# Layer-1 routed experts: row gathers run twelve tiles ahead on reused semaphores, with the tensor-engine loop unrolled

A Trainium2 kernel in raw Bass, reviewed for correctness before it was run.

## The reference

~~~python
import numpy as np
import jax
import jax.numpy as jnp
def _softmax(x, axis=-1):
    return jax.nn.softmax(x, axis=axis)
def _gelu(x):
    return jax.nn.gelu(x, approximate=True)
def _silu(x):
    return jax.nn.silu(x)
def _sigmoid(x):
    return jax.nn.sigmoid(x)
def _layernorm(x, axis=-1, eps=1e-05):
    m = jnp.mean(x, axis=axis, keepdims=True)
    v = jnp.var(x, axis=axis, keepdims=True)
    return (x - m) / jnp.sqrt(v + eps)
def _scatter_add(tgt, idx, src, axis=0):
    return tgt.at[idx].add(src)
def _segment_sum(src, seg, n):
    return jax.ops.segment_sum(src, seg, n)
kernel_name = 'mk_adaln_d2_jaxref_r8_d7e0b1'
def setup_inputs(seed: int=0):
    np.random.seed(seed)
    _w = jnp.asarray
    def _L0_attn_setup():
        import jax, jax.numpy as jnp
        import numpy as np
        D_MODEL = 128
        N_HEADS = 16
        HEAD_DIM = D_MODEL // N_HEADS
        KV_LATENT = 32
        LN_EPS = 1e-05
        def apply_rope(x):
            b, h, t, d = x.shape
            half = d // 2
            pos = jnp.arange(t, dtype=x.dtype)[:, None]
            inv_freq = 1.0 / 10000.0 ** (jnp.arange(half, dtype=x.dtype) / half)
            angles = pos * inv_freq[None, :]
            sin = jnp.sin(angles)[None, None]
            cos = jnp.cos(angles)[None, None]
            x1, x2 = (x[..., :half], x[..., half:])
            return jnp.concatenate([x1 * cos - x2 * sin, x1 * sin + x2 * cos], axis=-1)
        key = jax.random.key(seed)
        ks = jax.random.split(key, 6)
        d, L = (D_MODEL, KV_LATENT)
        s = 1.0 / np.sqrt(d)
        sl = 1.0 / np.sqrt(L)
        return {'x': jax.random.normal(ks[0], (2, 256, d), dtype=jnp.float32), 'W_q': jax.random.uniform(ks[1], (d, d), jnp.float32, -s, s), 'W_dkv': jax.random.uniform(ks[2], (d, L), jnp.float32, -s, s), 'W_uk': jax.random.uniform(ks[3], (L, d), jnp.float32, -sl, sl), 'W_uv': jax.random.uniform(ks[4], (L, d), jnp.float32, -sl, sl), 'W_o': jax.random.uniform(ks[5], (d, d), jnp.float32, -s, s), 'ln_gamma': jnp.ones((L,), jnp.float32), 'ln_beta': jnp.zeros((L,), jnp.float32)}
    _L0_attn_in = _L0_attn_setup()
    def _L0_ffn_setup():
        import jax, jax.numpy as jnp
        import numpy as np
        B, T, D, FF, E, TOP_K = (8, 256, 128, 512, 8, 2)
        key = jax.random.key(seed)
        kx, kr, k1, k2 = jax.random.split(key, 4)
        x = jax.random.normal(kx, (B, T, D), dtype=jnp.float32)
        Wr = jax.random.normal(kr, (E, D), dtype=jnp.float32) * 0.02
        W1 = jax.random.normal(k1, (E, D, FF), dtype=jnp.float32) * 0.02
        W2 = jax.random.normal(k2, (E, FF, D), dtype=jnp.float32) * 0.02
        return {'x': x, 'Wr': Wr, 'W1': W1, 'W2': W2}
    _L0_ffn_in = _L0_ffn_setup()
    _L0_c = _w((lambda *s: np.random.randn(*s).astype(np.float32) * 0.05)(1, 128))
    _L0_wmod = _w((lambda *s: np.random.randn(*s).astype(np.float32) * 0.05)(128, 6 * 128) * 128 ** (-0.5))
    def _L1_attn_setup():
        import jax, jax.numpy as jnp
        import numpy as np
        B, S, E, H = (4, 256, 128, 16)
        HD = E // H
        key = jax.random.key(seed)
        k_x, k_q, k_k, k_v, k_o = jax.random.split(key, 5)
        scale = 0.02
        x = jax.random.normal(k_x, (B, S, E), dtype=jnp.float32)
        Wq = jax.random.normal(k_q, (H, HD, HD), dtype=jnp.float32) * scale
        Wk = jax.random.normal(k_k, (H, HD, HD), dtype=jnp.float32) * scale
        Wv = jax.random.normal(k_v, (H, HD, HD), dtype=jnp.float32) * scale
        Wo = jax.random.normal(k_o, (E, E), dtype=jnp.float32) * scale
        return {'x': x, 'Wq': Wq, 'Wk': Wk, 'Wv': Wv, 'Wo': Wo}
    _L1_attn_in = _L1_attn_setup()
    def _L1_ffn_setup():
        import jax, jax.numpy as jnp
        import numpy as np
        TOP_K = 2
        def _ffn(x, gw, uw, dw):
            return jax.nn.silu(x @ gw.T) * (x @ uw.T) @ dw.T
        key = jax.random.key(seed)
        ks = jax.random.split(key, 8)
        w = lambda k, shape: jax.random.normal(k, shape, jnp.float32) * 0.02
        return dict(x=jax.random.normal(ks[0], (4, 256, 128), jnp.float32), gate_w=w(ks[1], (8, 128)), expert_gate=w(ks[2], (8, 352, 128)), expert_up=w(ks[3], (8, 352, 128)), expert_down=w(ks[4], (8, 128, 352)), shared_gate=w(ks[5], (352, 128)), shared_up=w(ks[6], (352, 128)), shared_down=w(ks[7], (128, 352)))
    _L1_ffn_in = _L1_ffn_setup()
    _L1_c = _w((lambda *s: np.random.randn(*s).astype(np.float32) * 0.05)(1, 128))
    _L1_wmod = _w((lambda *s: np.random.randn(*s).astype(np.float32) * 0.05)(128, 6 * 128) * 128 ** (-0.5))
    _d = {'L0_attn_x': _L0_attn_in['x'], 'L0_attn_W_q': _L0_attn_in['W_q'], 'L0_attn_W_dkv': _L0_attn_in['W_dkv'], 'L0_attn_W_uk': _L0_attn_in['W_uk'], 'L0_attn_W_uv': _L0_attn_in['W_uv'], 'L0_attn_W_o': _L0_attn_in['W_o'], 'L0_attn_ln_gamma': _L0_attn_in['ln_gamma'], 'L0_attn_ln_beta': _L0_attn_in['ln_beta'], 'L0_ffn_Wr': _L0_ffn_in['Wr'], 'L0_ffn_W1': _L0_ffn_in['W1'], 'L0_ffn_W2': _L0_ffn_in['W2'], 'L0_c': _L0_c, 'L0_wmod': _L0_wmod, 'L1_attn_Wq': _L1_attn_in['Wq'], 'L1_attn_Wk': _L1_attn_in['Wk'], 'L1_attn_Wv': _L1_attn_in['Wv'], 'L1_attn_Wo': _L1_attn_in['Wo'], 'L1_ffn_gate_w': _L1_ffn_in['gate_w'], 'L1_ffn_expert_gate': _L1_ffn_in['expert_gate'], 'L1_ffn_expert_up': _L1_ffn_in['expert_up'], 'L1_ffn_expert_down': _L1_ffn_in['expert_down'], 'L1_ffn_shared_gate': _L1_ffn_in['shared_gate'], 'L1_ffn_shared_up': _L1_ffn_in['shared_up'], 'L1_ffn_shared_down': _L1_ffn_in['shared_down'], 'L1_c': _L1_c, 'L1_wmod': _L1_wmod}
    _x0 = _d['L0_attn_x']
    _d['L0_attn_x'] = jax.random.normal(jax.random.fold_in(jax.random.key(seed), 1), (1, 2048, 128), dtype=_x0.dtype)
    del _x0
    return _d
def reference(L0_attn_x, L0_attn_W_q, L0_attn_W_dkv, L0_attn_W_uk, L0_attn_W_uv, L0_attn_W_o, L0_attn_ln_gamma, L0_attn_ln_beta, L0_ffn_Wr, L0_ffn_W1, L0_ffn_W2, L0_c, L0_wmod, L1_attn_Wq, L1_attn_Wk, L1_attn_Wv, L1_attn_Wo, L1_ffn_gate_w, L1_ffn_expert_gate, L1_ffn_expert_up, L1_ffn_expert_down, L1_ffn_shared_gate, L1_ffn_shared_up, L1_ffn_shared_down, L1_c, L1_wmod):
    def _L0_attn_ref(x, W_q, W_dkv, W_uk, W_uv, W_o, ln_gamma, ln_beta):
        import jax, jax.numpy as jnp
        import numpy as np
        D_MODEL = 128
        N_HEADS = 16
        HEAD_DIM = D_MODEL // N_HEADS
        KV_LATENT = 32
        LN_EPS = 1e-05
        def apply_rope(x):
            b, h, t, d = x.shape
            half = d // 2
            pos = jnp.arange(t, dtype=x.dtype)[:, None]
            inv_freq = 1.0 / 10000.0 ** (jnp.arange(half, dtype=x.dtype) / half)
            angles = pos * inv_freq[None, :]
            sin = jnp.sin(angles)[None, None]
            cos = jnp.cos(angles)[None, None]
            x1, x2 = (x[..., :half], x[..., half:])
            return jnp.concatenate([x1 * cos - x2 * sin, x1 * sin + x2 * cos], axis=-1)
        b, t, _ = x.shape
        q = (x @ W_q).reshape(b, t, N_HEADS, HEAD_DIM).transpose(0, 2, 1, 3)
        lat = x @ W_dkv
        mu = jnp.mean(lat, axis=-1, keepdims=True)
        var = jnp.mean(jnp.square(lat - mu), axis=-1, keepdims=True)
        lat = (lat - mu) * jax.lax.rsqrt(var + LN_EPS) * ln_gamma + ln_beta
        k = (lat @ W_uk).reshape(b, t, N_HEADS, HEAD_DIM).transpose(0, 2, 1, 3)
        v = (lat @ W_uv).reshape(b, t, N_HEADS, HEAD_DIM).transpose(0, 2, 1, 3)
        q = apply_rope(q)
        k = apply_rope(k)
        scores = jnp.einsum('bhqd,bhkd->bhqk', q, k) / jnp.sqrt(jnp.float32(HEAD_DIM))
        causal = jnp.tril(jnp.ones((t, t), dtype=bool))
        scores = jnp.where(causal[None, None], scores, -jnp.inf)
        attn = jax.nn.softmax(scores, axis=-1)
        out = jnp.einsum('bhqk,bhkd->bhqd', attn, v)
        out = out.transpose(0, 2, 1, 3).reshape(b, t, D_MODEL)
        return out @ W_o
    def _L0_ffn_ref(x, Wr, W1, W2):
        import jax, jax.numpy as jnp
        import numpy as np
        B, T, D, FF, E, TOP_K = (8, 256, 128, 512, 8, 2)
        Bs, Ts, Ds = x.shape
        Ne = Wr.shape[0]
        xf = x.reshape(-1, Ds)
        N = xf.shape[0]
        logits = xf @ Wr.T
        topk_vals, topk_idx = jax.lax.top_k(logits, TOP_K)
        w = jax.nn.softmax(topk_vals.astype(jnp.float32), axis=-1).astype(x.dtype)
        idx_flat = topk_idx.reshape(-1)
        w_flat = w.reshape(-1)
        sort_idx = jnp.argsort(idx_flat)
        rev = sort_idx // TOP_K
        sw = w_flat[sort_idx]
        perm = xf[rev]
        S = perm.shape[0]
        chunks = perm.reshape(Ne, S // Ne, Ds)
        h = jax.nn.gelu(jnp.einsum('ecd,edf->ecf', chunks, W1), approximate=False)
        eo = jnp.einsum('ecf,efd->ecd', h, W2).reshape(S, Ds)
        out = jnp.zeros((N, Ds), dtype=x.dtype).at[rev].add(eo * sw[:, None])
        return out.reshape(Bs, Ts, Ds)
    def _L1_attn_ref(x, Wq, Wk, Wv, Wo):
        import jax, jax.numpy as jnp
        import numpy as np
        B, S, E, H = (4, 256, 128, 16)
        HD = E // H
        b, s, e = x.shape
        xh = x.reshape(b, s, H, HD)
        q = jnp.einsum('bshd,hde->bshe', xh, Wq)
        k = jnp.einsum('bshd,hde->bshe', xh, Wk)
        v = jnp.einsum('bshd,hde->bshe', xh, Wv)
        scores = jnp.einsum('bqhd,bkhd->bhqk', q, k) / jnp.sqrt(jnp.float32(HD))
        causal = jnp.tril(jnp.ones((s, s), dtype=bool))
        scores = jnp.where(causal, scores, jnp.float32(-jnp.inf))
        attn = jax.nn.softmax(scores.astype(jnp.float32), axis=-1)
        out = jnp.einsum('bhqk,bkhd->bqhd', attn, v)
        out = out.reshape(b, s, e)
        return jnp.einsum('bse,ef->bsf', out, Wo)
    def _L1_ffn_ref(x, gate_w, expert_gate, expert_up, expert_down, shared_gate, shared_up, shared_down):
        import jax, jax.numpy as jnp
        import numpy as np
        TOP_K = 2
        def _ffn(x, gw, uw, dw):
            return jax.nn.silu(x @ gw.T) * (x @ uw.T) @ dw.T
        B, S, H = x.shape
        xf = x.reshape(-1, H)
        T = xf.shape[0]
        E = expert_gate.shape[0]
        shared = _ffn(xf, shared_gate, shared_up, shared_down)
        logits = xf @ gate_w.T
        probs = jax.nn.softmax(logits, axis=-1)
        topw, topi = jax.lax.top_k(probs, TOP_K)
        topw = topw / (topw.sum(-1, keepdims=True) + 1e-20)
        comb = jnp.zeros((T, E), xf.dtype).at[jnp.arange(T)[:, None], topi].add(topw)
        def body(acc, ws):
            gw, uw, dw, wcol = ws
            return (acc + _ffn(xf, gw, uw, dw) * wcol[:, None], None)
        routed, _ = jax.lax.scan(body, jnp.zeros_like(xf), (expert_gate, expert_up, expert_down, comb.T))
        return (shared + routed).reshape(B, S, H)
    x = L0_attn_x
    mod = (_silu(L0_c) @ L0_wmod).reshape(L0_c.shape[0], 6, 1, -1)
    sa, ca, ga, sb, cb, gb = (mod[:, 0], mod[:, 1], mod[:, 2], mod[:, 3], mod[:, 4], mod[:, 5])
    ga = (2 * (ga >= 0) - 1) * jnp.maximum(jnp.abs(ga), 0.25)
    gb = (2 * (gb >= 0) - 1) * jnp.maximum(jnp.abs(gb), 0.25)
    h = _layernorm(x, axis=-1) * (1 + ca) + sa
    x = x + ga * _L0_attn_ref(h, L0_attn_W_q, L0_attn_W_dkv, L0_attn_W_uk, L0_attn_W_uv, L0_attn_W_o, L0_attn_ln_gamma, L0_attn_ln_beta)
    h = _layernorm(x, axis=-1) * (1 + cb) + sb
    x = x + gb * _L0_ffn_ref(h, L0_ffn_Wr, L0_ffn_W1, L0_ffn_W2)
    mod = (_silu(L1_c) @ L1_wmod).reshape(L1_c.shape[0], 6, 1, -1)
    sa, ca, ga, sb, cb, gb = (mod[:, 0], mod[:, 1], mod[:, 2], mod[:, 3], mod[:, 4], mod[:, 5])
    ga = (2 * (ga >= 0) - 1) * jnp.maximum(jnp.abs(ga), 0.25)
    gb = (2 * (gb >= 0) - 1) * jnp.maximum(jnp.abs(gb), 0.25)
    h = _layernorm(x, axis=-1) * (1 + ca) + sa
    x = x + ga * _L1_attn_ref(h, L1_attn_Wq, L1_attn_Wk, L1_attn_Wv, L1_attn_Wo)
    h = _layernorm(x, axis=-1) * (1 + cb) + sb
    x = x + gb * _L1_ffn_ref(h, L1_ffn_gate_w, L1_ffn_expert_gate, L1_ffn_expert_up, L1_ffn_expert_down, L1_ffn_shared_gate, L1_ffn_shared_up, L1_ffn_shared_down)
    return x
_drawn_inputs = setup_inputs
def setup_inputs(seed=0):
    import zlib
    import numpy as np
    out = dict(_drawn_inputs(seed))
    spreads = {'L0_attn_ln_gamma': (1.0, 0.6), 'L0_attn_ln_beta': (0.0, 0.738)}
    factors = {'L0_attn_W_q': 8.0,
     'L0_attn_W_dkv': 8.0,
     'L0_attn_W_uk': 8.0,
     'L0_attn_W_uv': 4.885,
     'L0_attn_W_o': 4.904,
     'L0_ffn_Wr': 6.791,
     'L0_ffn_W1': 6.01,
     'L0_ffn_W2': 5.942,
     'L0_c': 3.477,
     'L0_wmod': 3.538,
     'L1_attn_Wq': 47.84,
     'L1_attn_Wk': 49.045,
     'L1_attn_Wv': 8.0,
     'L1_attn_Wo': 8.0,
     'L1_ffn_gate_w': 8.0,
     'L1_ffn_expert_gate': 8.0,
     'L1_ffn_expert_up': 8.0,
     'L1_ffn_expert_down': 8.0,
     'L1_ffn_shared_gate': 8.0,
     'L1_ffn_shared_up': 8.0,
     'L1_ffn_shared_down': 8.0,
     'L1_c': 8.0,
     'L1_wmod': 8.0}
    for name, (base, spread) in spreads.items():
        noise = np.random.default_rng([zlib.crc32(name.encode()), seed]).standard_normal(out[name].shape)
        drawn = base * np.exp(spread * noise) if base else spread * noise
        out[name] = jnp.asarray(drawn.astype(out[name].dtype))
    for name, factor in factors.items():
        out[name] = (out[name] * factor).astype(out[name].dtype)
    return out
~~~

## The kernel before

This version passed the check below.

Parts that the change does not touch are left out, as marked.

~~~python
import numpy as np
import concourse.bass as bass
from concourse import mybir
from concourse.alu_op_type import AluOpType as ALU
from contextlib import ExitStack
from itertools import accumulate
from collections import namedtuple
F32 = mybir.dt.float32
BF = mybir.dt.bfloat16
U32 = mybir.dt.uint32
I32 = mybir.dt.int32
ACT = mybir.ActivationFunctionType
AX = mybir.AxisListType
P = 128
T = 2048
D = 128
H, HD = 16, 8
TILES = T // P
CH = 512
NC4 = T // CH
TPC = CH // P
LAT = 32
E8 = 8
FF0, FF1 = 512, 352
EPS = 1e-5
NEG = -1e30
SCALE = float(1 / np.sqrt(np.float32(HD)))
GH = 4
NG = H // GH
SHIFT0 = 96
MXBUF = 3
RTILES1 = 2 * T // P + E8 - 1
SLOTS = RTILES1 + 1
# ... lines 34 to 36 left out
ROW = D + 2
PACK = [("consts", C_W), ("wq0", D), ("wdkv", LAT), ("wo0", D), ("wo1", D), ("wr0", E8), ("wr1", E8), ("w1small", 3 * HD)]
W_PACK = sum(w for _, w in PACK)
W_MOD = 2 + 12 * D
UNITS = [(0, 0), (0, 1), (0, 2), (0, 3), (1, 3), (1, 1), (1, 0), (1, 2),
         (2, 2), (2, 3), (2, 1), (3, 3), (2, 0), (3, 0), (3, 1), (3, 2)]
STEPS = [(g, Q, kb) for g, Q in UNITS for kb in range(TPC * (Q + 1))]
NU, NST = len(UNITS), len(STEPS)
UNIT = [UNITS.index(s[:2]) for s in STEPS]
FIRST = [UNIT.index(u) for u in range(NU)] + [NST]
FIRST_UNIT = [min(u for u, x in enumerate(UNITS) if x[0] == g) for g in range(NG)]
LAST = [max(s for s, x in enumerate(STEPS) if x[0] == g) for g in range(NG)]
TURN_LAG = 3
DIFF_LEAD = 3
GREED = .2
CLOCK = 2330.
LOAD_US = 32.
KD_IN = 22.
# ... lines 55 to 78 left out
def schedule():
# ... lines 80 to 94 left out
    while k < len(base) or s < NST or norms:
        b = len(rot) % MXBUF
        if norms and norms[0][0] <= pe or (k == len(base) and s == NST):
# ... lines 98 to 103 left out
            if kind == "norm":
                Q = UNITS[x][1]
# ... lines 106 to 169 left out
ORDER, ROT, _ = schedule()
NROT = len(ROT)
DIFFS = [k for k, (kind, x) in enumerate(ROT) if kind == "diff"]
DIFF_OF = {ROT[k][1]: n for n, k in enumerate(DIFFS)}
ND, NDVE = len(DIFFS), NROT - len(DIFFS)
FREED = list(accumulate(int(kind != "diff") for kind, _ in ROT))
ROT_OF = {x: k for k, (kind, x) in enumerate(ROT) if kind == "max"}
RELUS = 3
ATTT_AT = {x: k for k, (kind, x) in enumerate(ROT) if kind == "attT"}
NORM_AT = {x: k for k, (kind, x) in enumerate(ROT) if kind == "norm"}
# ... lines 180 to 185 left out
def open_first(nc, m, dram):
    with ExitStack() as ctx:
        sb = lambda n, s, d=F32: ctx.enter_context(nc.sbuf_tensor(n, s, d))
# ... lines 189 to 201 left out
        NS = len(steps)
# ... lines 203 to 212 left out
        VBANK = (1, 2, 4, 3)
# ... lines 214 to 223 left out
        with nc.Block() as block:
# ... lines 225 to 253 left out
            def _(pe):
                def turn(c):
                    if c >= 2:
                        pe.wait_ge(ht_ready, c - 1)
                    ln.wait_chunk(pe, c)
                    for t4 in range(TPC):
                        mm = pe.transpose(bank[1 + c % 2][:, t4 * P:(t4 + 1) * P], xn[:, c * TPC + t4], m.consts[:, C_ID:C_ID + P])
                    mm.then_inc(turned, 1)
                def latent(c):
                    pe.wait_ge(ht_ready, c + 1)
# ... lines 264 to 326 left out
            def _(act):
                def turned_out(c):
                    if c == 0:
                        act.wait_ge(modc_ready.sem, 5)
                    act.wait_ge(turned, c + 1)
                    act.activation(hT[:, cols(c)], bank[1 + c % 2], ACT.Identity, bias=m.modc[:, 0:1], scale=m.modc[:, 1:2]).then_inc(ht_ready, 1)
                def hi(n):
# ... lines 334 to 467 left out
            def _(g):
                for z, rows in enumerate((m.KS[0], m.QS[0])):
                    g.memset(rows[64:P].bitcast(F32), 0.).then_inc(pool_set, 1)
                    g.wait_ge(pool_set, z + 1)
                g.memset(m.VS[0][:], 0.).then_inc(pool_set, 1)
# ... lines 473 to 494 left out
class LayerNorm:
    def __init__(self, nc, ctx, m, n, xn):
        self.xn, self.taken = xn, 0
        self.roots = (0, NC4, NC4 + 1, 2 * NC4 + 1)[n]
        sb = lambda name, s: ctx.enter_context(nc.sbuf_tensor(f"{name}_ln{n}", s, F32))
# ... lines 500 to 504 left out
    def stats(self, v, c):
# ... lines 506 to 513 left out
        self.taken += 1
        v.wait_ge(self.var_ready, self.base + self.taken)
    def take_root(self, act, c=None):
        n, cs = (NC4, slice(0, TILES)) if c is None else (c + 1, slice(c * TPC, (c + 1) * TPC))
# ... lines 518 to 537 left out
def open_second(nc, m, dram):
    with ExitStack() as ctx:
        sb = lambda name, s, d=F32: ctx.enter_context(nc.sbuf_tensor(f"{name}_pj1", s, d))
# ... lines 541 to 545 left out
        NS = len(steps)
# ... lines 547 to 550 left out
        with nc.Block() as block:
# ... lines 552 to 566 left out
            def _(pe):
                def turn(c):
                    ln.wait_chunk(pe, c)
                    if c >= 2:
                        pe.wait_ge(ht_ready, c - 1)
                    for t4 in range(TPC):
                        mm = pe.transpose(bank[c % 2][:, t4 * P:(t4 + 1) * P], xn[:, c * TPC + t4], m.consts[:, C_ID:C_ID + P])
                    mm.then_inc(turned, 1)
                def heads(c):
                    pe.wait_ge(ht_ready, c + 1)
# ... lines 577 to 595 left out
            def _(act):
                def turned_out(c):
                    act.wait_ge(turned, c + 1)
                    act.activation(hT[:, cols(c)], bank[c % 2], ACT.Identity, bias=m.modc[:, 4:5], scale=m.modc[:, 5:6]).then_inc(ht_ready, 1)
                def hi(n):
# ... lines 601 to 657 left out
Q_LOADS, K_LOADS = 9, 3
LOADS = 1 + 3 + 3 + 1
# ... lines 660 to 662 left out
def clear_shift(eng, m, dram, p, done):
    eng.dma_start(m.QS[p][SHIFT0:SHIFT0 + 2 * GH], bass.AP(dram["zrow"].tensor, 0, [[T, 2 * GH], [0, GH], [1, T]])).then_inc(done, 16)
KD_AT = 3 * T
def load_q(eng, m, L, dram, g, cols, done):
# ... lines 667 to 681 left out
def load_group(eng, m, L, dram, g, done, before, under_way=2):
# ... lines 683 to 692 left out
    for n, (dst, src) in enumerate(moves):
# ... lines 694 to 696 left out
        eng.dma_start(dst, src).then_inc(done[n % 2], 16)
def load_rows(sp, m, L, dram, got):
    for c in range(NC4):
        sp.dma_start(got[:, c * TPC:(c + 1) * TPC].rearrange("p b i d -> p b (i d)"),
                     dram[f"eo{L}"][0:2 * T].rearrange("(b p i) d -> p b (i d)", p=P, i=2)[:, c * TPC:(c + 1) * TPC]).then_inc(m.sem(f"rows_back{c}"), 16)
def add_rows(v, m, L, c, got):
    added = m.sem("cb_added")
    v.wait_ge(m.sem(f"rows_back{c}"), 16 * (L + 1))
    for i in range(2):
        xs = m.x[:, c * TPC:(c + 1) * TPC]
        v.tensor_tensor(xs, xs, got[:, c * TPC:(c + 1) * TPC, i], ALU.add).then_inc(added, 1)
        v.wait_ge(added, 2 * (L * NC4 + c) + i + 1)
def attention(nc, m, L, dram, weight_loads, ln):
    with ExitStack() as ctx:
        sb = lambda name, s, d=F32: ctx.enter_context(nc.sbuf_tensor(f"{name}_at{L}", s, d))
        QS, KS = m.QS, m.KS
        VS = m.VS
# ... lines 714 to 739 left out
        RB, SB, UB = L * NROT, L * NST, L * NU
        GB = L * NG // 2
# ... lines 742 to 745 left out
        with nc.Block() as block:
# ... lines 747 to 768 left out
            def _(g):
# ... lines 770 to 790 left out
                chained(g.tensor_tensor(kd[:, 2], t, kd[:, 1], ALU.subtract))
                g.dma_start(bass.AP(dram[f"kd_parts{L}"].tensor, 0, [[CH, P], [P * CH, 3], [1, CH]]), kd).then_inc(kd_stored, 16)
                for p in range(2):
                    g.memset(m.KD[p][64:P].bitcast(F32), 0.).then_inc(kd_set, 1)
# ... lines 795 to 797 left out
                if L == 0:
                    for z, rows in enumerate((KS[1], QS[1])):
                        g.memset(rows[64:P].bitcast(F32), 0.).then_inc(pool_set, 1)
                        g.wait_ge(pool_set, 5 + z)
                    g.dma_start(KS[1][SHIFT0:SHIFT0 + 2 * GH], dram["zo"]).then_inc(s_("ones_in1"), 16)
# ... lines 803 to 815 left out
            def _(pe):
# ... lines 817 to 822 left out
                def rotate(k):
# ... lines 824 to 827 left out
                    else:
                        pe.wait_ge(mx_free, freed(k - MXBUF) if k >= MXBUF else MXBUF + L * NDVE)
                    if kind in ("max", "diff"):
                        gg, Q, j, qb, c = x
# ... lines 832 to 994 left out
def route(nc, m, L, dram, ln, experts, shared=None):
    with ExitStack() as ctx:
        sb = lambda name, s, d=F32: ctx.enter_context(nc.sbuf_tensor(f"{name}_rt{L}", s, d))
# ... lines 998 to 1009 left out
        is_lo = m.vall[:].rearrange("p b d -> p (b d)").bitcast(F16).rearrange("p (t s) -> p t s", s=P)
        found, filled, empty, row = sb("found", [P, 2, SLOTS]), sb("filled", [P, SLOTS]), sb("empty", [P, SLOTS]), sb("row", [P, SLOTS])
        tot, run = sb("tot", [P, E8, TILES]), sb("run", [P, E8, TILES])
        rank = sb("rank", S3)
        npad, cmp, endt, texp = sb("npad", [P, E8]), sb("cmp", [P, E8, TILES]), sb("endt", [P, E8]), sb("texp", [P, 40])
        zero8, ones = sb("zero8", [P, P]), sb("ones", [P, P])
        xn = m.rows[:, :, 0:D]
        ln.xn = xn
        rows_ready, split_ready, told_ready, lo_ready, found_ready = (m.sem("rt_" + n) for n in "rows split told lo found".split())
        grid = sb("grid", [P, 40, E8])
        turned, ht_ready, logits_ready, counted = (m.sem("rt_" + n) for n in "turned ht logits counted".split())
        both_ready, exp_in, exp_out, token_ready = (m.sem("rt_" + n) for n in "both exp_in exp_out token".split())
        k = m.rt_chain
        s4 = L * NC4
        C = m.consts
# ... lines 1025 to 1028 left out
        with nc.Block() as block:
            @block.sync
            def _(sp):
                sp.wait_ge(rows_ready, L + 1)
                for c in range(NC4):
                    ln.wait_chunk(sp, c)
                    sp.dma_start(dram[f"table{L}"].rearrange("(b p) d -> p b d", p=P)[:, c * TPC:(c + 1) * TPC],
                                 m.rows[:, c * TPC:(c + 1) * TPC]).then_inc(m.sem("rt_stored"), 16)
                later.on_sync(sp)
            @block.tensor
            def _(pe):
                def turn(c):
                    ln.wait_chunk(pe, c)
                    for t4 in range(TPC):
                        mm = pe.transpose(m.bank[c][:, t4 * P:(t4 + 1) * P], xn[:, c * TPC + t4], C[:, C_ID:C_ID + P])
                    mm.then_inc(turned, 1)
                turn(0)
                for c in range(NC4):
                    if c + 1 < NC4:
                        turn(c + 1)
                    pe.wait_ge(ht_ready, s4 + c + 1)
                    for b in range(c * TPC, (c + 1) * TPC):
# ... lines 1051 to 1071 left out
            def _(act):
                ln.take_root(act)
                for c in range(NC4):
                    act.wait_ge(turned, s4 + c + 1)
                    act.activation(hT[:, c * CH:(c + 1) * CH], m.bank[c][:], ACT.Identity, bias=m.modc[:, 4 * L + 2:4 * L + 3],
                                   scale=m.modc[:, 4 * L + 3:4 * L + 4]).then_inc(ht_ready, 1)
                act.wait_ge(exp_in, L + 1)
                if L == 0:
                    act.activation(ex[:], dif[:], ACT.Exp).then_inc(exp_out, 1)
                else:
                    act.activation(f2(val[:]), f2(val[:]), ACT.Exp).then_inc(exp_out, 1)
                if shared:
# ... lines 1084 to 1086 left out
            def _(v):
# ... lines 1088 to 1122 left out
                if L == 0:
# ... lines 1124 to 1126 left out
                    v.wait_ge(k.sem, k.next())
                    v.reciprocal(m.rows[:, :, D], sm[:]).then_inc(k.sem, 1)
                    v.wait_ge(k.sem, k.next())
                    v.tensor_tensor(dif[:], ex[:], m.rows[:, :, D], ALU.mult).then_inc(k.sem, 1)
                    v.wait_ge(k.sem, k.next())
                    v.tensor_tensor(m.rows[:, :, D + 1], dif[:], m.rows[:, :, D], ALU.subtract).then_inc(rows_ready, 1)
                else:
                    v.tensor_tensor(sm[:], m1[:], m2[:], ALU.add).then_inc(k.sem, 1)
                    v.tensor_tensor(dif[:], m2[:], m1[:], ALU.subtract).then_inc(k.sem, 1)
# ... lines 1136 to 1139 left out
                    v.wait_ge(k.sem, k.next())
                    v.tensor_tensor(m.rows[:, :, D], m1[:], sm[:], ALU.mult).then_inc(k.sem, 1)
                    v.wait_ge(k.sem, k.next())
                    v.tensor_tensor(m.rows[:, :, D + 1], dif[:], sm[:], ALU.mult).then_inc(rows_ready, 1)
                v.wait_ge(counted, L + 1)
                v.tensor_copy(tot[:], m.bank[5][:, P:2 * P].rearrange("p (b e) -> p e b", e=E8)).then_inc(k.sem, 1)
# ... lines 1146 to 1195 left out
                v.tensor_tensor(told, is_hi, C[:, C_TK:C_TK + 2 * TILES].unsqueeze(2).to_broadcast(S32), ALU.mult).then_inc(told_ready, 1)
                for t in range(2 * TILES):
                    ins = v.tensor_scalar(is_lo[:, t], m.iota[:], lo[:, t:t + 1], None, ALU.is_equal)
                    if t % 8 == 7:
                        ins.then_inc(lo_ready, 1)
                v.wait_ge(found_ready, L + 1)
                v.tensor_copy(found[:], m.bank[4][:, 2 * P:2 * P + 2 * SLOTS].rearrange("p (i s) -> p i s", i=2)).then_inc(k.sem, 1)
                wait_own()
                v.tensor_tensor(filled[:], found[:, 0], found[:, 1], ALU.add).then_inc(k.sem, 1)
                v.tensor_scalar(m.second[:], found[:, 1], 0., None, ALU.is_gt).then_inc(k.sem, 1)
                wait_own(2)
                v.tensor_scalar(m.token[:], filled[:], -1., 0., ALU.add, ALU.max).then_inc(token_ready, 1)
                v.tensor_scalar(empty[:], filled[:], 0., None, ALU.is_equal).then_inc(k.sem, 1)
                v.scalar_tensor_tensor(row[:], filled[:], 2., m.second[:], ALU.mult, ALU.add).then_inc(k.sem, 1)
                wait_own(2)
                v.tensor_tensor(empty[:], empty[:], C[:, C_TR:C_TR + SLOTS], ALU.mult).then_inc(k.sem, 1)
                wait_own()
                v.scalar_tensor_tensor(m.dest[:], row[:], -2., empty[:], ALU.add, ALU.add).then_inc(m.sem("rt_dest"), 1)
                if shared:
                    shared.on_vector(v)
                later.on_vector(v)
            @block.gpsimd
            def _(g):
                if shared:
                    shared.on_pool(g)
                g.wait_ge(m.sem("rt_stored"), 16 * NC4 * (L + 1))
                g.wait_ge(token_ready, L + 1)
                for n in range(TPC):
                    take(g, m, L, dram, n)
                later.on_pool(g)
def take(g, m, L, dram, n):
    e, t4 = (n % 4, 0) if L else (n // TPC, n % TPC)
    g.indirect_dma_start(out=m.got[e][:, t4], out_offset=None, in_=dram[f"table{L}"],
                         in_offset=bass.IndirectOffsetOnAxis(ap=m.token[:, n:n + 1], axis=0)).then_inc(m.sem(f"f{L}_taken{e}"), 16)
def put(g, m, L, dram, n, rows, done):
    g.indirect_dma_start(out=dram[f"eo{L}"], out_offset=bass.IndirectOffsetOnAxis(ap=m.dest[:, n:n + 1], axis=0),
                         in_=rows, in_offset=None).then_inc(done, 16)
class SharedExpert:
    ON_POOL = 9
    def __init__(self, m, gw, uw, dw):
        self.m, self.gw, self.uw, self.dw = m, gw, uw, dw
        free = [q[:].bitcast(F32).rearrange("p j t -> p (j t)") for q in m.QS]
        self.hid = [free[0][:, 3 * i * CH:3 * (i + 1) * CH].rearrange("p (f t) -> p f t", f=3) for i in range(2)]
        self.sg = [free[0][:, (6 + i) * CH:(7 + i) * CH] for i in range(2)]
        self.up = [free[1][:, i * CH:(i + 1) * CH] for i in range(2)]
        (self.gu_ready, self.silu_done, self.up_out, self.pool_hid, self.dve_hid, self.down_ready, self.x_done, self.folded) = (
            m.sem("sh_" + n) for n in "gu silu up_out pool_hid dve_hid down x folded".split())
    def wait_hidden(self, eng, n):
        if n < self.ON_POOL:
            eng.wait_ge(self.pool_hid, n + 1)
        else:
            eng.wait_ge(self.dve_hid, n + 1 - self.ON_POOL)
    def gate_up(self, pe, n):
        m, S = self.m, E8
        c, f = divmod(n, 3)
        o, w = BLOCKS1[f]
        if n - 2 >= self.ON_POOL:
            self.wait_hidden(pe, n - 2)
        elif n >= 2:
            pe.wait_ge(self.up_out, n - 1)
        for z, wt in enumerate((self.gw, self.uw)):
            mm = pe.matmul(m.bank[2 * (n % 2) + z][0:w], wt[:, S, o:o + w], m.hT[:, c * CH:(c + 1) * CH], start=True, stop=True)
        mm.then_inc(self.gu_ready, 1)
    def down(self, pe, c):
        m, S = self.m, E8
        if c == 0:
# ... lines 1262 to 1264 left out
        self.wait_hidden(pe, 3 * c + 2)
        for t4 in range(TPC):
            for f, (o, w) in enumerate(BLOCKS1):
                mm = pe.matmul(m.bank[7 - c % 2][:, t4 * P:(t4 + 1) * P], self.hid[c % 2][0:w, f, t4 * P:(t4 + 1) * P],
                               self.dw[0:w, S, f], start=f == 0, stop=f == 2)
        mm.then_inc(self.down_ready, 1)
    def first_products(self, pe):
        for n in range(3):
            self.gate_up(pe, n)
    def second_products(self, pe):
        self.gate_up(pe, 3)
        self.down(pe, 0)
        for n in range(4, 7):
            self.gate_up(pe, n)
        self.down(pe, 1)
    def last_products(self, pe):
        self.gate_up(pe, 7)
        self.gate_up(pe, 8)
        self.gate_up(pe, 9)
        self.down(pe, 2)
        self.gate_up(pe, 10)
        self.gate_up(pe, 11)
        self.down(pe, 3)
    def on_act(self, act):
        for n in range(3 * NC4):
# ... lines 1290 to 1296 left out
    def on_pool(self, g):
        down = self.dw[:, E8]
        g.tensor_tensor(down, down, self.m.gates[:, 3:4, :].to_broadcast([P, 3, D]), ALU.mult).then_inc(self.folded, 1)
        for n in range(self.ON_POOL):
            c, f = divmod(n, 3)
# ... lines 1302 to 1328 left out
def experts0(nc, m, dram, ctx, w1, w2):
    sb = lambda name, s, d=F32: ctx.enter_context(nc.sbuf_tensor(f"{name}_f0", s, d))
    rows, weight = m.got, [sb(f"weight{i}", [P, TPC]) for i in range(2)]
    hT = [m.weights[:, 2 * E8 * FF0 + i * CH:2 * E8 * FF0 + (i + 1) * CH] for i in range(2)]
    hid = [m.back[:, 8 * i:8 * (i + 1)].rearrange("p b i d -> p (b i d)").rearrange("p (f c) -> p f c", c=CH) for i in range(2)]
    eo = [m.vall[:, 4 * i:4 * i + 4] for i in range(4)] + [m.hT[:].rearrange("p (b d) -> p b d", d=D)[:, 4 * i:4 * i + 4] for i in range(4)]
    taken, weighted, stored = [m.sem(f"f0_taken{i}") for i in range(E8)], m.sem("f0_weighted"), m.sem("f0_stored")
    turned, ht_ready, up_ready, hid_ready, down_ready, eo_ready = (m.sem("f0_" + n) for n in "turned ht up hid down eo".split())
    FB = FF0 // P
    bank = m.bank
    def on_pool(g):
        for n in range(TPC, E8 * TPC):
            take(g, m, 0, dram, n)
        g.wait_ge(m.sem("rt_dest"), 1)
        for e in range(E8):
            for t4 in range(TPC):
                g.wait_ge(eo_ready, e * TPC + t4 + 1)
                put(g, m, 0, dram, e * TPC + t4, eo[e][:, t4], stored)
        g.wait_ge(stored, 16 * TPC * E8)
    def on_sync(sp):
        sp.wait_ge(stored, 16 * TPC * E8)
        load_rows(sp, m, 0, dram, m.back)
    def on_tensor(pe):
        def turn(e):
            pe.wait_ge(taken[e], 16 * TPC)
            for t4 in range(TPC):
                mm = pe.transpose(bank[e % 2][:, t4 * P:(t4 + 1) * P], rows[e][:, t4, 0:D], m.consts[:, C_ID:C_ID + P])
            mm.then_inc(turned, 1)
        turn(0)
        for e in range(E8):
            pe.wait_ge(ht_ready, e + 1)
# ... lines 1360 to 1363 left out
            if e + 1 < E8:
                turn(e + 1)
            if e >= 2:
                pe.wait_ge(eo_ready, (e - 1) * TPC)
            for t4 in range(TPC):
                for f in range(FB):
                    if t4 == 0:
                        pe.wait_ge(hid_ready, e * FB + f + 1)
                    mm = pe.matmul(bank[6 + e % 2][:, t4 * P:(t4 + 1) * P], hid[e % 2][:, f, t4 * P:(t4 + 1) * P], w2[:, e * FB + f],
                                   start=f == 0, stop=f == FB - 1)
            mm.then_inc(down_ready, 1)
    def on_act(act):
        def modulate(e):
            act.wait_ge(turned, e + 1)
            act.activation(hT[e % 2][:], bank[e % 2][:], ACT.Identity, bias=m.modc[:, 2:3], scale=m.modc[:, 3:4]).then_inc(ht_ready, 1)
        modulate(0)
# ... lines 1380 to 1382 left out
                    act.wait_ge(down_ready, e - 1)
                act.wait_ge(up_ready, e * FB + f + 1)
                act.activation(hid[e % 2][:, f], bank[2 + f][:], ACT.Gelu).then_inc(hid_ready, 1)
            if e + 1 < E8:
                modulate(e + 1)
    def on_vector(v):
        def weigh(e):
            v.wait_ge(taken[e], 16 * TPC)
            w = weight[e % 2][:]
            if e >= 2:
                v.wait_ge(eo_ready, (e - 1) * TPC)
            v.tensor_tensor(w, rows[e][:, :, D + 1], m.second[:, e * TPC:(e + 1) * TPC], ALU.mult).then_inc(weighted, 1)
            v.wait_ge(weighted, 2 * e + 1)
            v.tensor_tensor(w, w, rows[e][:, :, D], ALU.add).then_inc(weighted, 1)
        weigh(0)
        for e in range(E8):
            if e + 1 < E8:
                weigh(e + 1)
            v.wait_ge(weighted, 2 * e + 2)
            v.wait_ge(down_ready, e + 1)
            for t4 in range(TPC):
                v.scalar_tensor_tensor(eo[e][:, t4], bank[6 + e % 2][:, t4 * P:(t4 + 1) * P], weight[e % 2][:, t4:t4 + 1],
                                       m.gates[:, 1], ALU.mult, ALU.mult).then_inc(eo_ready, 1)
    return Engines(on_sync, on_tensor, on_act, on_vector, on_pool)
BLOCKS1 = [(0, P), (P, P), (2 * P, FF1 - 2 * P)]
def experts1(nc, m, dram, ctx, gw, uw, dw):
    sb = lambda name, s, d=F32: ctx.enter_context(nc.sbuf_tensor(f"{name}_f1", s, d))
    rows, weight = [r[:, 0] for r in m.got], [sb(f"weight{i}", [P, 1]) for i in range(4)]
    weighted = m.sem("f1_weighted")
    free, at = m.QS[1][:].bitcast(F32).rearrange("p j t -> p (j t)"), 2 * CH
    def part(w):
        nonlocal at
        at += w
        return free[:, at - w:at]
    hT = [part(P) for i in range(2)]
    sg = [part(FF1) for i in range(2)]
    hid = [part(FF1) for i in range(2)]
    hidT = [part(3 * P).rearrange("p (f t) -> p f t", t=P) for i in range(2)]
    eo = [part(D) for i in range(4)]
    taken, stored = [m.sem(f"f1_taken{i}") for i in range(4)], [m.sem(f"f1_stored{i}") for i in range(4)]
    (turned, ht_ready, gu_ready, silu_done, hid_ready, hid_turned, hidT_ready, down_ready, eo_ready) = (
        m.sem("f1_" + n) for n in "turned ht gu silu hid hid_turned hidT down eo".split())
    G, U, X, O = m.bank[0:2], m.bank[2:4], m.bank[4:6], m.bank[6:8]
    N, ident = RTILES1, m.consts[:, C_ID:C_ID + P]
    Q4 = ROWS1 // P // 4
    def on_pool(g):
        g.wait_ge(m.sem("rt_dest"), 2)
        for n in range(4, N + 7):
            if n < N:
                g.wait_ge(turned, n - 3)
                g.wait_ge(weighted, n - 3)
                take(g, m, 1, dram, n)
            if n >= 7:
                g.wait_ge(eo_ready, n - 6)
                put(g, m, 1, dram, n - 7, eo[(n - 7) % 4][:], stored[(n - 7) % 4])
        for z in range(4):
            g.wait_ge(stored[z], 16 * len(range(z, N, 4)))
    def on_sync(sp):
        for z in range(4):
            sp.wait_ge(stored[z], 16 * len(range(z, N, 4)))
        load_rows(sp, m, 1, dram, m.back)
    def on_tensor(pe):
        expert = lambda n: pe.value_load(m.tile_expert[0:1, bass.ds(n, 1)], min_val=0, max_val=E8 - 1)
        def turn(z, q):
            pe.wait_ge(taken[z], 16 * (q + 1))
            pe.transpose(X[z % 2][:, 0:P], rows[z][:, 0:D], ident).then_inc(turned, 1)
        def gate_up(n, z):
            e = expert(n)
            pe.wait_ge(ht_ready, n + 1)
            pe.matmul(G[z % 2][:, 0:FF1], hT[z % 2][:], gw[:, bass.ds(e, 1), :], start=True, stop=True)
            pe.matmul(U[z % 2][:, 0:FF1], hT[z % 2][:], uw[:, bass.ds(e, 1), :], start=True, stop=True).then_inc(gu_ready, 1)
        def turn_hidden(n, z, later=True):
            if later:
                pe.wait_ge(ht_ready, n + 3)
            pe.wait_ge(hid_ready, n + 1)
            for f, (o, w) in enumerate(BLOCKS1):
                mm = pe.transpose(X[z % 2][0:w, (f + 1) * P:(f + 2) * P], hid[z % 2][:, o:o + w], ident)
            mm.then_inc(hid_turned, 1)
        def down(n, z, reused=True):
            e = expert(n)
            if reused:
                pe.wait_ge(eo_ready, n - 1)
            pe.wait_ge(hidT_ready, n + 1)
            for f, (o, w) in enumerate(BLOCKS1):
                mm = pe.matmul(O[z % 2][:, 0:P], hidT[z % 2][0:w, f], dw[0:w, bass.ds(e, 1), f], start=f == 0, stop=f == 2)
            mm.then_inc(down_ready, 1)
        turn(0, 0)
        turn(1, 0)
        gate_up(0, 0)
        for n in range(1, 5):
            turn((n + 1) % 4, (n + 1) // 4)
            gate_up(n, n % 4)
            turn_hidden(n - 1, (n - 1) % 4)
            if n >= 2:
                down(n - 2, (n - 2) % 4, n >= 4)
        with pe.Fori(1, Q4 - 1) as i:
            for z in range(1, 5):
                turn((z + 1) % 4, i + (z + 1) // 4)
                gate_up(4 * i + z, z % 4)
                turn_hidden(4 * i + z - 1, (z - 1) % 4)
                down(4 * i + z - 2, (z - 2) % 4)
        for n in range(4 * Q4 - 3, N):
            if n + 1 < N:
                turn((n + 1) % 4, (n + 1) // 4)
            gate_up(n, n % 4)
            turn_hidden(n - 1, (n - 1) % 4, n + 1 < N)
            down(n - 2, (n - 2) % 4)
        turn_hidden(N - 1, (N - 1) % 4, False)
        down(N - 2, (N - 2) % 4)
        down(N - 1, (N - 1) % 4)
    def on_act(act):
        def modulate(n, z):
            act.wait_ge(turned, n + 1)
            act.activation(hT[z % 2][:], X[z % 2][:, 0:P], ACT.Identity, bias=m.modc[:, 6:7], scale=m.modc[:, 7:8]).then_inc(ht_ready, 1)
        def silu(n, z, reused=True):
            if reused:
                act.wait_ge(hid_ready, n - 1)
            act.wait_ge(gu_ready, n + 1)
            act.activation(sg[z % 2][:], G[z % 2][:, 0:FF1], ACT.Silu).then_inc(silu_done, 1)
        modulate(0, 0)
        for n in range(4):
            modulate(n + 1, n + 1)
            silu(n, n, n >= 2)
        with act.Fori(1, Q4 - 1) as i:
            for z in range(4):
                modulate(4 * i + z + 1, z + 1)
                silu(4 * i + z, z)
        for n in range(4 * Q4 - 4, N):
            if n + 1 < N:
                modulate(n + 1, n + 1)
            silu(n, n)
    def on_vector(v):
        def weigh(n):
            z = n % 4
            if n >= 4:
                v.wait_ge(eo_ready, n - 3)
            v.wait_ge(taken[z], 16 * (n // 4 + 1))
            v.scalar_tensor_tensor(weight[z][:], rows[z][:, D + 1:D + 2], m.second[:, n:n + 1], rows[z][:, D:D + 1],
                                   ALU.mult, ALU.add).then_inc(weighted, 1)
        def hidden(n):
            v.wait_ge(silu_done, n + 1)
            v.tensor_tensor(hid[n % 2][:], U[n % 2][:, 0:FF1], sg[n % 2][:], ALU.mult).then_inc(hid_ready, 1)
        def hidden_turned(n):
            v.wait_ge(hid_turned, n + 1)
            v.tensor_copy(hidT[n % 2][:], X[n % 2][:, P:4 * P].rearrange("p (f t) -> p f t", t=P)).then_inc(hidT_ready, 1)
        def finish(n):
            if n >= 4:
                v.wait_ge(stored[n % 4], 16 * (n // 4))
            v.wait_ge(down_ready, n + 1)
            v.wait_ge(weighted, n + 1)
            v.scalar_tensor_tensor(eo[n % 4][:], O[n % 2][:, 0:P], weight[n % 4][:], m.gates[:, 3], ALU.mult, ALU.mult).then_inc(eo_ready, 1)
        weigh(0)
        for n in range(N + 2):
            if n + 1 < N:
                weigh(n + 1)
            if n < N:
                hidden(n)
            if 1 <= n <= N:
                hidden_turned(n - 1)
            if n >= 2:
                finish(n - 2)
    return Engines(on_sync, on_tensor, on_act, on_vector, on_pool)
def combine(nc, m, dram, out):
    with ExitStack() as ctx:
        got = m.back
        added, written = m.sem("cb_added"), m.sem("cb_written")
        with nc.Block() as block:
            @block.vector
            def _(v):
                for c in range(NC4):
                    add_rows(v, m, 1, c, got)
            @block.sync
            def _(sp):
# ... lines 1556 to 1559 left out
class Memory:
    def __init__(self, nc, ctx):
        sb = lambda n, s, d=F32: ctx.enter_context(nc.sbuf_tensor(n, s, d))
        self.sems = {}
        self.new_sem = lambda n: ctx.enter_context(nc.semaphore(n))
# ... lines 1565 to 1582 left out
        self.iota = sb("iota", [P, P], F16)
        self.token, self.dest, self.second = sb("token", [P, SLOTS], U32), sb("dest", [P, SLOTS], U32), sb("second", [P, SLOTS])
        self.tile_expert = sb("tile_expert", [P, 40], I32)
        self.st = [ctx.enter_context(nc.psum_tensor(f"st{i}", [P, 2, CH], F32)) for i in range(2)]
        self.mxb = [ctx.enter_context(nc.psum_tensor(f"mx{i}", [P, CH], F32)) for i in range(MXBUF)]
        self.avb = ctx.enter_context(nc.psum_tensor("av", [P, CH], F32))
# ... lines 1589 to 1592 left out
    def sem(self, name):
        if name not in self.sems:
            self.sems[name] = self.new_sem(name)
        return self.sems[name]
def adaln_two_layers(nc, *aps):
    dram = dict(zip(INPUTS, aps))
    out = aps[-1]
    for L in range(2):
        for key in ("q_parts", "k_parts"):
            dram[f"{key}{L}"] = nc.dram_tensor(f"{key}{L}", [3 * P, T], BF).ap()
        dram[f"kd_parts{L}"] = nc.dram_tensor(f"kd_parts{L}", [3 * P, CH], BF).ap()
        dram[f"table{L}"] = nc.dram_tensor(f"table{L}", [T, ROW], F32).ap()
        dram[f"eo{L}"] = nc.dram_tensor(f"eo{L}", [2 * T + (0, ROWS1)[L], D], F32).ap()
    with ExitStack() as ctx:
        m = Memory(nc, ctx)
        open_first(nc, m, dram)
        for L in range(2):
# ... lines 1610 to 1613 left out
            with ExitStack() as wctx:
                if L == 0:
                    w1 = m.weights[:, 0:E8 * FF0].rearrange("p (e f) -> p e f", f=FF0)
                    w2 = m.weights[:, E8 * FF0:2 * E8 * FF0].rearrange("p (k d) -> p k d", d=D)
                    weight_loads = [(w1[:, e], dram["w1"][e]) for e in range(E8)] + [
                        (w2[:, 4 * e:4 * e + 4], dram["w2"][e].rearrange("(k p) d -> p k d", p=P)) for e in range(E8)]
                else:
                    n1 = (E8 + 1) * FF1
                    gw, uw = (m.weights[:, i * n1:(i + 1) * n1].rearrange("p (e f) -> p e f", f=FF1) for i in range(2))
# ... lines 1623 to 1628 left out
                m.back = lctx.enter_context(nc.sbuf_tensor(f"back{L}", [P, TILES, 2, D], F32))
                m.hT = wctx.enter_context(nc.sbuf_tensor(f"hT{L}", [P, T], F32))
                m.rows = wctx.enter_context(nc.sbuf_tensor(f"rows{L}", [P, TILES, ROW], F32))
                m.got = [wctx.enter_context(nc.sbuf_tensor(f"taken{L}_{z}", [P, TPC, ROW], F32)) for z in range((E8, 4)[L])]
                if L == 0:
                    route(nc, m, L, dram, ln, lambda at: experts0(nc, m, dram, at, w1, w2))
                else:
                    route(nc, m, L, dram, ln, lambda at: experts1(nc, m, dram, at, gw, uw, dw), SharedExpert(m, gw, uw, dw))
        combine(nc, m, dram, out)
INPUTS = ["x", "mod", "pack", "lpack", "cos", "sin", "zo", "zrow", "w1", "w2", "gw", "uw", "dw"]
def layout(i):
# ... lines 1640 to 1651 left out
    consts[:, C_TK:C_TK + 2 * TILES] = np.tile(P * np.arange(TILES), 2)[None, :] + q[:, None] + 1
# ... lines 1653 to 1664 left out
    by_row = lambda t: np.tile(np.repeat(t.astype(np.float32), H, 0), (2, 1))
    by_element = lambda w: w.reshape(-1, H, HD).transpose(0, 2, 1).reshape(-1, P)
    return {
        "x": a["L0_attn_x"][0], "cos": by_row(np.cos(ang)), "sin": by_row(np.sin(ang)),
        "zo": ones, "zrow": np.zeros((2 * GH, T), np.dtype("bfloat16")),
# ... lines 1670 to 1676 left out
def kernel(**inputs):
    import concourse.bacc as bacc
    from concourse.bass_utils import run_bass_kernel_spmd
    nc = bacc.Bacc("TRN2", target_bir_lowering=False, num_devices=1)
    arrays, args = {}, []
    laid = layout(inputs)
    for name in INPUTS:
        a = np.ascontiguousarray(laid[name])
        arrays[f"in_{name}_dram"] = a
        args.append(nc.dram_tensor(f"in_{name}_dram", a.shape, mybir.dt.from_np(a.dtype), kind="ExternalInput").ap())
    args.append(nc.dram_tensor("out_0_dram", (1, T, D), F32, kind="ExternalOutput").ap())
    adaln_two_layers(nc, *args)
    r = run_bass_kernel_spmd(nc, [arrays], core_ids=[0])
    return r.results[0]["out_0_dram"]
~~~

## The change

The change lets the layer-1 row gathers run twelve tiles ahead of their use instead of four. It spreads them over the four sub-tiles of the first three `taken1_z` buffers, which were allocated but only a quarter used. No semaphores are added: slots 0 to 7 continue the layer-0 `f0_taken` counters and slots 8 to 11 use the four `f1_taken` counters. The Pool loop becomes one put followed by one refill, and the PE loop is fully unrolled because the slot period is now twelve.

~~~diff
--- before.py
+++ after.py
@@ -1219,15 +1219,23 @@
                 if shared:
                     shared.on_pool(g)
                 g.wait_ge(m.sem("rt_stored"), 16 * NC4 * (L + 1))
                 g.wait_ge(token_ready, L + 1)
-                for n in range(TPC):
+                for n in range(AHEAD[L]):
                     take(g, m, L, dram, n)
                 later.on_pool(g)
+TAKEN1 = 12
+AHEAD = (TPC, TAKEN1)
+def taken_sem(m, L, z):
+    return m.sem(f"f0_taken{z}" if z < E8 else f"f1_taken{z - E8}")
+def taken_count(n):
+    z, q = n % TAKEN1, n // TAKEN1
+    return 16 * (q + 1 + (TPC if z < E8 else 0))
 def take(g, m, L, dram, n):
-    e, t4 = (n % 4, 0) if L else (n // TPC, n % TPC)
+    e, t4 = (n % TAKEN1 // TPC, n % TPC) if L else (n // TPC, n % TPC)
+    z = n % TAKEN1 if L else e
     g.indirect_dma_start(out=m.got[e][:, t4], out_offset=None, in_=dram[f"table{L}"],
-                         in_offset=bass.IndirectOffsetOnAxis(ap=m.token[:, n:n + 1], axis=0)).then_inc(m.sem(f"f{L}_taken{e}"), 16)
+                         in_offset=bass.IndirectOffsetOnAxis(ap=m.token[:, n:n + 1], axis=0)).then_inc(taken_sem(m, L, z), 16)
 def put(g, m, L, dram, n, rows, done):
     g.indirect_dma_start(out=dram[f"eo{L}"], out_offset=bass.IndirectOffsetOnAxis(ap=m.dest[:, n:n + 1], axis=0),
                          in_=rows, in_offset=None).then_inc(done, 16)
 class SharedExpert:
@@ -1406,9 +1414,9 @@
     return Engines(on_sync, on_tensor, on_act, on_vector, on_pool)
 BLOCKS1 = [(0, P), (P, P), (2 * P, FF1 - 2 * P)]
 def experts1(nc, m, dram, ctx, gw, uw, dw):
     sb = lambda name, s, d=F32: ctx.enter_context(nc.sbuf_tensor(f"{name}_f1", s, d))
-    rows, weight = [r[:, 0] for r in m.got], [sb(f"weight{i}", [P, 1]) for i in range(4)]
+    rows, weight = [r[:, t4] for r in m.got for t4 in range(TPC)], [sb(f"weight{i}", [P, 1]) for i in range(4)]
     weighted = m.sem("f1_weighted")
     free, at = m.QS[1][:].bitcast(F32).rearrange("p j t -> p (j t)"), 2 * CH
     def part(w):
         nonlocal at
@@ -1418,35 +1426,34 @@
     sg = [part(FF1) for i in range(2)]
     hid = [part(FF1) for i in range(2)]
     hidT = [part(3 * P).rearrange("p (f t) -> p f t", t=P) for i in range(2)]
     eo = [part(D) for i in range(4)]
-    taken, stored = [m.sem(f"f1_taken{i}") for i in range(4)], [m.sem(f"f1_stored{i}") for i in range(4)]
+    taken, stored = [taken_sem(m, 1, i) for i in range(TAKEN1)], [m.sem(f"f1_stored{i}") for i in range(4)]
     (turned, ht_ready, gu_ready, silu_done, hid_ready, hid_turned, hidT_ready, down_ready, eo_ready) = (
         m.sem("f1_" + n) for n in "turned ht gu silu hid hid_turned hidT down eo".split())
     G, U, X, O = m.bank[0:2], m.bank[2:4], m.bank[4:6], m.bank[6:8]
     N, ident = RTILES1, m.consts[:, C_ID:C_ID + P]
     Q4 = ROWS1 // P // 4
     def on_pool(g):
         g.wait_ge(m.sem("rt_dest"), 2)
-        for n in range(4, N + 7):
-            if n < N:
-                g.wait_ge(turned, n - 3)
-                g.wait_ge(weighted, n - 3)
-                take(g, m, 1, dram, n)
-            if n >= 7:
-                g.wait_ge(eo_ready, n - 6)
-                put(g, m, 1, dram, n - 7, eo[(n - 7) % 4][:], stored[(n - 7) % 4])
+        for n in range(N):
+            g.wait_ge(eo_ready, n + 1)
+            put(g, m, 1, dram, n, eo[n % 4][:], stored[n % 4])
+            if n + TAKEN1 < N:
+                g.wait_ge(turned, n + 1)
+                g.wait_ge(weighted, n + 1)
+                take(g, m, 1, dram, n + TAKEN1)
         for z in range(4):
             g.wait_ge(stored[z], 16 * len(range(z, N, 4)))
     def on_sync(sp):
         for z in range(4):
             sp.wait_ge(stored[z], 16 * len(range(z, N, 4)))
         load_rows(sp, m, 1, dram, m.back)
     def on_tensor(pe):
         expert = lambda n: pe.value_load(m.tile_expert[0:1, bass.ds(n, 1)], min_val=0, max_val=E8 - 1)
-        def turn(z, q):
-            pe.wait_ge(taken[z], 16 * (q + 1))
-            pe.transpose(X[z % 2][:, 0:P], rows[z][:, 0:D], ident).then_inc(turned, 1)
+        def turn(n):
+            pe.wait_ge(taken[n % TAKEN1], taken_count(n))
+            pe.transpose(X[n % 2][:, 0:P], rows[n % TAKEN1][:, 0:D], ident).then_inc(turned, 1)
         def gate_up(n, z):
             e = expert(n)
             pe.wait_ge(ht_ready, n + 1)
             pe.matmul(G[z % 2][:, 0:FF1], hT[z % 2][:], gw[:, bass.ds(e, 1), :], start=True, stop=True)
@@ -1465,29 +1472,18 @@
             pe.wait_ge(hidT_ready, n + 1)
             for f, (o, w) in enumerate(BLOCKS1):
                 mm = pe.matmul(O[z % 2][:, 0:P], hidT[z % 2][0:w, f], dw[0:w, bass.ds(e, 1), f], start=f == 0, stop=f == 2)
             mm.then_inc(down_ready, 1)
-        turn(0, 0)
-        turn(1, 0)
+        turn(0)
+        turn(1)
         gate_up(0, 0)
-        for n in range(1, 5):
-            turn((n + 1) % 4, (n + 1) // 4)
+        for n in range(1, N):
+            if n + 1 < N:
+                turn(n + 1)
             gate_up(n, n % 4)
-            turn_hidden(n - 1, (n - 1) % 4)
+            turn_hidden(n - 1, (n - 1) % 4, n + 1 < N)
             if n >= 2:
                 down(n - 2, (n - 2) % 4, n >= 4)
-        with pe.Fori(1, Q4 - 1) as i:
-            for z in range(1, 5):
-                turn((z + 1) % 4, i + (z + 1) // 4)
-                gate_up(4 * i + z, z % 4)
-                turn_hidden(4 * i + z - 1, (z - 1) % 4)
-                down(4 * i + z - 2, (z - 2) % 4)
-        for n in range(4 * Q4 - 3, N):
-            if n + 1 < N:
-                turn((n + 1) % 4, (n + 1) // 4)
-            gate_up(n, n % 4)
-            turn_hidden(n - 1, (n - 1) % 4, n + 1 < N)
-            down(n - 2, (n - 2) % 4)
         turn_hidden(N - 1, (N - 1) % 4, False)
         down(N - 2, (N - 2) % 4)
         down(N - 1, (N - 1) % 4)
     def on_act(act):
@@ -1515,10 +1511,11 @@
         def weigh(n):
             z = n % 4
             if n >= 4:
                 v.wait_ge(eo_ready, n - 3)
-            v.wait_ge(taken[z], 16 * (n // 4 + 1))
-            v.scalar_tensor_tensor(weight[z][:], rows[z][:, D + 1:D + 2], m.second[:, n:n + 1], rows[z][:, D:D + 1],
+            row = rows[n % TAKEN1]
+            v.wait_ge(taken[n % TAKEN1], taken_count(n))
+            v.scalar_tensor_tensor(weight[z][:], row[:, D + 1:D + 2], m.second[:, n:n + 1], row[:, D:D + 1],
                                    ALU.mult, ALU.add).then_inc(weighted, 1)
         def hidden(n):
             v.wait_ge(silu_done, n + 1)
             v.tensor_tensor(hid[n % 2][:], U[n % 2][:, 0:FF1], sg[n % 2][:], ALU.mult).then_inc(hid_ready, 1)
~~~

## The check

The check is the build for the chip, then a run in the instruction-level simulator with its race detector on. The run must end, and the outputs must be finite and agree with the reference within bounds. The ways it can end:

A. it passes
B. a data race: two accesses to the same memory (SBUF, PSUM or DRAM) that nothing orders, a PSUM bank conflict among them
C. a semaphore race: a wait that different increments can meet, or an increment or clear that is not ordered with a wait and can change what the wait sees
D. deadlock or hang: instructions wait on each other for ever, whether the build finds the cycle, the simulator stops, or the run times out
E. NaN or inf turns up in an output or on the way
F. wrong values: finite, but they differ from the reference by more than the check allows
G. a read of memory that was never written or still holds another tile's data, or an access out of bounds
H. the build refuses the kernel: no space, an operand or instruction that the hardware rules do not allow, or a check of the builder such as low-precision accumulation
I. the chip stops the program with an error

## The review, before the run

**Gather slots (least trusted).** Pool writes them through `take`; PE `turn` and DVE `weigh` read them.
- For layer 1, `n % TAKEN1 // TPC` parses as `(n % 12) // 4`, giving 0..2. `t4 = n % 4`, and 4 divides 12.
- The list `[r[:, t4] for r in m.got for t4 in range(TPC)]` therefore holds the same slot at index `n % 12`. Layer 1 has four `got` tensors of `[P, TPC, ROW]`, so 12 of 16 slots are used and SBUF does not grow.
- Refill n+12 is issued after `g.wait_ge(turned, n + 1)` and `g.wait_ge(weighted, n + 1)`, which are the completions of the two readers of tile n. There is no overwrite in flight.
- The first twelve gathers follow `token_ready` and `rt_stored`. They run in a new block on buffers that this layer has not yet used.
- An omitted line could use sub-tiles 1..3 of `got` as scratch. No visible line does.

**Reused semaphores.**
- Layer 0 makes four gathers per `f0_taken{e}`, ending at 64. Its PE and DVE waits are for exactly 64 and lie in the earlier block.
- Tile 0 of layer 1 waits for 16·(0+1+4) = 80. Tile 12 waits for 96 and tile 38 (z=2, q=3) for 128. Tile 8 uses `f1_taken0` at 16, and tile 32 uses it at 48.
- Each semaphore has one gather in flight, because the next on that slot waits for both consumers, whose own waits came first. No partial increments can mix.
- The total number of semaphores is unchanged: the names are the old eight plus the old four.

**Deadlock.**
- Pool waits for `eo_ready` n+1 after issuing gathers through n+11.
- DVE reaches `finish(n)` in trip n+2, after `weigh(n+3)`. It needs only gather n+3. PE `turn` is also at most n+3 there.
- `finish(n)` waits for put n-4, which Pool issues on `eo_ready` n-3. The cycle has slack.
- N = 39: puts cover 0..38 and refills 12..38. The final waits on `stored` match `len(range(z, N, 4))`.

**PE loop.** Trips 1..38 keep the old order.
- X: `turn(n+1)` overwrites the bank modulated for n-1, and `gate_up(n-1)` already waited for `ht_ready` n. DVE's read of that bank for n-3 is covered by the `hidT_ready` n-2 wait in `down(n-3)`.
- `turn_hidden(n-1)` waits for `ht_ready` n+2, so ACT has left the bank before PE writes it. At n = 38 `later` is False, as there is no tile 39.
- G and U: `gate_up(n)` follows the `hid_ready` n-1 wait of the previous trip.
- O: `down(n-2)` waits for `eo_ready` n-3 from n = 4, as before. The tail calls after the loop are untouched.
- ACT keeps its `Fori`. It sees the same `turned` and `gu_ready` totals of 39.

**Other buffers.**
- `weight[n%4]` is still guarded by `eo_ready` n-3, and `eo[n%4]` by `stored`. At most four puts are outstanding.
- hT, hid, sg and hidT have the same producers and the same waits.

**Build.**
- The unrolled PE makes 78 `value_load`s, where the old head, loop body and tail made about 22. Each value is short-lived, and the old straight-line sections already used the same form with integer n. Bacc allocates registers, so lifetimes should not pile up.
- `AHEAD` and `taken_sem` are defined after `route` in the module but before any call.
- Twelve queued gathers are fewer than the 32 that layer 0 issues without a wait.

**Numerics and initialisation.** The operands and arithmetic are the same. Every slot is filled before it is read, and token indices are clamped at zero. `n` stays below 39 of the 40 columns in `m.token`.

Chances: A 89%, B 3%, C 2%, D 2%, E 0.5%, F 1%, G 0.5%, H 1.5%, I 0.5%.
Forecast: A.

## The result

The version passed the check. It also gave the right result on a Trainium2 chip.

## Which parts matter

Each of these was run through the same check:

- the change without its part at lines 1422 to 1422 (from `taken, stored = [m.sem(f"f1_taken{i}") for i in range(4)], [m.sem(f"f1`) of the kernel before: was refused by the build ("IndexError: list index out of range /   line 1038, in route: @block.tensor /   line 1070, in _: later.on_tensor(pe)")
- the change without its part at lines 1430 to 1437 (from `for n in range(4, N + 7):`) of the kernel before: failed with a data race ("RaceCondition: Single-core race (core 0) / WRITE(taken1_1) without proper synchronization with prior op WRITE(taken1_1) that updates f0_taken4 to 80, but this WRITE only waited on f0_taken4 >= 64. Both are SDMA packets (numbered per (queue, engine) ring, over the whole run, in the order their producers registered them): prior is packets on SWDGE queue 0 (qPoolDynamic) engines 0,1,2,3,4,5,6,7,8,9,10,11,12,13,14,15 (#121 on engine 0); current is packets on SWDGE queue 0 (qPoolDynamic) engines 0,1,2,3,4,5,6,7,8,9,10,11,12,13,14,15 (#129 on engine 0): same r")

## Why

**Refill of a gather slot.** Tile n uses slot n % 12. Its row buffer is read twice: by the PE transpose in `turn(n)`, which increments `turned`, and by the DVE op in `weigh(n)`, which increments `weighted`. Pool issues the gather of tile n+12 into the same slot only after `g.wait_ge(turned, n + 1)` and `g.wait_ge(weighted, n + 1)`. Both readers of tile n are then complete. Pool has also waited for `eo_ready` n+1 by that point, and `finish(n)` itself waits for `down_ready` and `weighted` n+1. Whether either direct wait could be dropped was not run.

**The Pool loop had to change together with the lead.** One run settles this. With `AHEAD` at 12 and the old loop from tile 4, tiles 4 to 11 are gathered a second time. The old loop's first trip waits only for `turned` 1 and `weighted` 1, which says nothing of tile 4. The detector reported `WRITE(taken1_1) without proper synchronization with prior op WRITE(taken1_1) that updates f0_taken4 to 80`. By the code this is tile 4: slot 4 is `m.got[1][:, 0]`, on `f0_taken4`. The packet numbers 121 and 129 are eight apart, which fits tiles 4 to 11 followed by tile 4 again.

**Counters carried over from layer 0.** Layer 0 makes four gathers on each `f0_taken{e}`, so each ends at 64. `taken_count` adds `TPC` for slots 0 to 7, so tile 4 waits for 16·(0+1+4) = 80. The race message shows the same 64 and 80. Slots 8 to 11 count from zero on `f1_taken0` to `f1_taken3`. Without the `TPC` term, a wait for 16 would already be met and PE could read a row before it landed (not run).

**One gather in flight per counter.** The Trainium skill's page "DMA: Bandwidth & Descriptors" warns that two transfers in flight on one semaphore can fill each other's count. In layer 1 the next gather on a counter follows both readers of the last one, and those readers had waited for the full count.

**Index and list agree.** `take` writes `m.got[(n % 12) // 4][:, n % 4]`, and `rows` is flattened in the same order. The `taken` list must have twelve entries. Left at four, the build ended with `IndexError: list index out of range` in `later.on_tensor(pe)`. Counting the unrolled loop, `turn(n + 1)` first asks for index 4 in trip n = 3.

**No cycle.** On Pool, `put(n)` waits for `eo_ready` n+1 after gathers up to n+11 have been issued. On DVE, `finish(n)` stands in trip n+2, after `weigh(n+3)`, so it needs gathers only up to n+3. Its `stored` wait is for put n-4, which Pool issues earlier. A lead too short to cover n+3 at `put(n)` would close a cycle (not run).

**Unrolled PE loop.** A slot number with period 12 does not fit the old four-tile loop body, and unrolling makes it a plain integer. Order is kept:
- `turn(n+1)` reuses an X bank after the earlier `gate_up(n-1)` waited for `ht_ready` n and `down(n-3)` waited for `hidT_ready` n-2.
- `gate_up(n)` follows the `hid_ready` n-1 wait in `turn_hidden(n-2)`.
- `down(n-2)` waits for `eo_ready` n-3 from n = 4.
- In the last trip, n = 38, `n + 1 < N` is false. The wait for `ht_ready` 40, which 39 tiles never reach, is therefore skipped.

**What the evidence does not settle.** No run isolates the unroll, the `TPC` offset, or the two direct refill waits. Whether new semaphore names would also have built is not shown, nor is any change in speed.

## On a chip

The version also gave the right result on a Trainium2 chip, so correctness there does not rest on the simulator alone. The Trainium skill's page "Debugging Trainium Hangs" lists too many descriptors for the Pool queue's SBUF carveout as a cause of hangs; whether the simulator models that limit is not shown, but the chip run completed with twelve gathers queued. Nothing shown says how often the chip run was repeated or whether the kernel became faster.

## The review in hindsight

The forecast was right. The deciding step was tying each refill to both readers of the same slot: "Refill n+12 is issued after `g.wait_ge(turned, n + 1)` and `g.wait_ge(weighted, n + 1)`". The run with the old Pool loop raced because its waits belonged to a different tile.

The semaphore sums were worked with real numbers. The 64 left by layer 0 and a first layer-1 value of 80 appear again in the race message. The deadlock argument compared the lead of Pool with the need of DVE in code order, which is what closes that letter.

One figure stands on less than it seems. "where the old head, loop body and tail made about 22" depends on `Q4`, and so on `ROWS1`, whose definition is among the lines left out. Counting gives 22 for `Q4` = 10, and 30 for `Q4` = 9. The 78 for the new code needs only N = 39, and the conclusion does not hang on the older figure.

## What to carry to other kernels

When a prefetch is deepened, change the initial issues, the refill loop and the refill's waits together: the run with the old refill loop gathered tiles twice and raced on a buffer. Every list indexed by the slot must grow with the slot period, as the refused build shows. When a DMA semaphore is carried over from an earlier phase, add that phase's final value to each wait, and check that no wait on it can be met by the increments of a later transfer in flight.
